# A change to a kernel

A Trainium2 kernel in raw Bass. Each change is traced through the code before it is run; then its result is given, and at the end why.

## The inputs

From the reference program:

~~~python
kernel_name = 'mk_dlrm_tower_d1_rec_r8_18cb6b'
~~~

The reference program's inputs, by name, type and shape:

~~~text
dense_ctx: float32 [2048, 16]
ids: int32 [2048, 32]
tbl_0: float32 [125000, 16]
tbl_1: float32 [12500, 16]
tbl_2: float32 [1000, 16]
tbl_3: float32 [1000, 16]
tbl_4: float32 [12500, 16]
tbl_5: float32 [1250, 16]
tbl_6: float32 [125000, 16]
tbl_7: float32 [12500, 16]
tbl_8: float32 [1000, 16]
tbl_9: float32 [1250, 16]
tbl_10: float32 [1250, 16]
tbl_11: float32 [1000, 16]
tbl_12: float32 [1250, 16]
tbl_13: float32 [1250, 16]
tbl_14: float32 [1250, 16]
tbl_15: float32 [125000, 16]
tbl_16: float32 [1000, 16]
tbl_17: float32 [125000, 16]
tbl_18: float32 [1250, 16]
tbl_19: float32 [12500, 16]
tbl_20: float32 [12500, 16]
tbl_21: float32 [1000, 16]
tbl_22: float32 [1000, 16]
tbl_23: float32 [12500, 16]
tbl_24: float32 [125000, 16]
tbl_25: float32 [12500, 16]
tbl_26: float32 [1250, 16]
tbl_27: float32 [1250, 16]
tbl_28: float32 [1000, 16]
tbl_29: float32 [125000, 16]
tbl_30: float32 [1000, 16]
tbl_31: float32 [12500, 16]
W_top1: float32 [208, 512]
b_top1: float32 [512]
W_top2: float32 [512, 256]
b_top2: float32 [256]
W_top3: float32 [256, 1]
L0_rec_W0: float32 [32, 32, 64]
L0_rec_W1: float32 [32, 64, 64]
L0_rec_W2: float32 [32, 64, 64]
~~~

## The kernel

This version passes the check below. Lines that stand in the diff are not repeated here, as marked.

~~~python
from contextlib import ExitStack
import concourse.bass as bass
import numpy as np
from concourse import mybir
FP32 = mybir.dt.float32
F32R = mybir.dt.float32r
I32 = mybir.dt.int32
U32 = mybir.dt.uint32
ACT = mybir.ActivationFunctionType
ALU = mybir.AluOpType
AX = mybir.AxisListType
B, M, D, K = 2048, 32, 16, 64
NB = 128
BT = B // NB
BLK = 512
PAIRS = B * D // (2 * BLK)
H1, H2 = 512, 256
# ... lines 18 to 41 stand in the diff
def within(x, low, high):
    return not is_int(x) or low <= x <= high
class Step:
    def __init__(self, c, k):
        self.c, self.k = c, k
# ... lines 47 to 55 stand in the diff
        return (STEP0 + self.k + d) % 2
    def tile_parity(self, d=0):
        return ((STEP0 + self.k + d) // 2) % 2
    def at(self, d):
        if is_int(self.s):
            return peeled(self.s + d) if 0 <= self.s + d <= LAST else None
# ... lines 62 to 101 stand in the diff
    for s in range(STEP0):
        one_step(None, peeled(s))
    with eng.Fori(0, LOOPS) as c:
        for k in range(UNROLL):
            one_step(c, Step(c, k))
    for s in range(STEP0 + UNROLL * LOOPS, LAST + 1):
        one_step(None, peeled(s))
def tower(nc, dense, ids, tables, w_top1, b_top1, w_top2, b_top2, w_top3, w0, w1, w2,
          sel_rows, sel_sums, identity, out):
    with ExitStack() as ctx:
        def sb(name, shape, dt=FP32):
            return ctx.enter_context(nc.sbuf_tensor(name, shape, dt))
        def pb(name, shape):
            return ctx.enter_context(nc.psum_tensor(name, shape, FP32))
# ... lines 116 to 121 stand in the diff
        wk = {1: sb("w1s", [128, NT, K]), 2: sb("w2s", [128, NT, K])}
        wt_a = sb("wt_a", [128, H1])
        wt_b = sb("wt_b", [128, H1])
        wt_c = sb("wt_c", [ND + 1, H1])
        wt2 = sb("wt2", [128, H1 // 128, H2])
        wt3 = sb("wt3", [128, H2 // 128])
        bt2 = sb("bt2", [128, H2 // 128])
        idx = [sb(f"idx{i}", [128, M], I32) for i in range(2)]
# ... lines 130 to 140 stand in the diff
        dense_now = sb("dense_now", [ND + 1, NB])
        z2 = sb("z2", [128, 2, BLK])
        z = {1: [mixed[0:64, i * BLK:(i + 1) * BLK] for i in range(2)], 2: [z2[:, i, :] for i in range(2)]}
        zh23 = sb("zh23", [128, 2, 2 * NB])
        zh = {1: mixed[0:64, 2 * BLK:2 * BLK + 2 * NB], 2: zh23[:, 0, :], 3: zh23[:, 1, :]}
# ... lines 146 to 163 stand in the diff
        exch = pb("exch", [128, BLK])
        s_ids = [sem(f"ids_loaded{i}") for i in range(2)]
        s_const = sem("consts_loaded")
        s_w0 = sem("w0_loaded")
        s_w12 = sem("w12_loaded")
        s_wtop = sem("wtop_loaded")
        s_gather = sem("gathered")
        s_go = sem("gather_may_start")
        s_sel = sem("selectors_ready")
        s_ones = sem("ones_ready")
        s_prep = sem("w0_steps")
        s_u = sem("u_ready")
        s_dtr = sem("dense_transposed")
        s_dt = sem("dense_t_ready")
        s_high = sem("high_ready")
        s_low = sem("low_ready")
        s_ev = sem("event_ready")
        s_taken = sem("event_taken")
        s_l0 = sem("l0_tile_done")
# ... lines 183 to 189 stand in the diff
        s_half = sem("z_halved")
        s_zr = sem("z_reduced")
# ... lines 192 to 197 stand in the diff
                t, p = s // 4, 32 * (s % 4)
                for lo, hi, wrap in ((0, M - s, 0), (M - s, M, M)):
                    if hi == lo:
                        continue
                    first = lo * M + lo + s - wrap
                    n = hi - lo
                    yield (w0_mh[p + lo:p + hi, t, :], w0_flat[first:first + (M + 1) * (n - 1) + 1:M + 1, :])
                    if 0 < s < M // 2:
                        first = (lo + s - wrap) * M + lo
                        yield (w0_hm[p + lo:p + hi, t, :],
                               w0_flat[first:first + (M + 1) * (n - 1) + 1:M + 1, :])
        W0_DMAS = len(list(w0_pieces())) + 2
        block = ctx.enter_context(nc.Block())
        @block.sync
        def _(sp):
            def load_ids(b, par):
                sp.dma_start(idx[par][:, :], ids[bass.ds(b * NB, NB), :]).then_inc(s_ids[par], 16)
            load_ids(0, 0)
            load_ids(1, 1)
            sp.dma_start(dense_in[:, :, 0:ND], dense.rearrange("(t p) f -> p t f", p=NB)).then_inc(s_const, 16)
            sp.dma_start(ident[:, :], identity).then_inc(s_const, 16)
            sp.dma_start(rows_raw[:, :, :], sel_rows).then_inc(s_const, 16)
            sp.dma_start(sums_raw[:, :, :], sel_sums).then_inc(s_const, 16)
            for l, w in ((1, w1), (2, w2)):
                for mi in range(2):
                    sp.dma_start(wk[l][64 * mi:64 * mi + 64, :, :],
                                 w.rearrange("(i two) h k -> two h i k", two=2)[mi]).then_inc(s_w12, 16)
            sp.dma_start(wt_a[:, :], w_top1[0:2 * K, :]).then_inc(s_wtop, 16)
            for h in range(2):
                sp.dma_start(wt_b[64 * h:64 * h + 64, :], w_top1[2 * K:3 * K, :]).then_inc(s_wtop, 16)
            sp.dma_start(wt_c[0:ND, :], w_top1[3 * K:3 * K + ND, :]).then_inc(s_wtop, 16)
            sp.dma_start(wt_c[ND:ND + 1, :], b_top1.rearrange("(a n) -> a n", a=1)).then_inc(s_wtop, 16)
            sp.dma_start(wt2[:, :, :], w_top2.rearrange("(k p) n -> p k n", p=128)).then_inc(s_wtop, 16)
            sp.dma_start(wt3[:, :], w_top3.rearrange("(k p) n -> p (k n)", p=128),
                         allow_slow_non_contiguous=True).then_inc(s_wtop, 16)
            sp.dma_start(bt2[:, :], b_top2.rearrange("(k p) -> p k", p=128),
                         allow_slow_non_contiguous=True).then_inc(s_wtop, 16)
            sp.wait_ge(s_gather, 16 * M)
            load_ids(2, 0)
            def tile_traffic(b, par, load):
                if load:
                    sp.wait_ge(s_gather, 16 * M * (b + 2))
                    load_ids(b + 3, 1 - par)
                sp.wait_ge(s_y, b + 1)
                sp.dma_start(out.rearrange("b one -> one b")[:, bass.ds(b * NB, NB)], y[:, bass.ds(b * NB, NB)])\
                    .then_inc(s_out, 16)
            with sp.Fori(0, BT - 4, 2) as b:
                tile_traffic(b, 0, True)
                tile_traffic(b + 1, 1, True)
            for b in range(BT - 4, BT):
                tile_traffic(b, b % 2, b + 3 < BT)
            sp.wait_ge(s_out, 16 * BT)
        @block.gpsimd
        def _(pool):
            def gather(b, par, nth, lo, hi):
                if lo == 0:
                    pool.wait_ge(s_ids[par], 16 * nth)
                    if not is_int(b) or b > 0:
                        pool.wait_ge(s_low, b)
                        pool.wait_ge(s_high, b)
                pool.sem_inc(s_go, 1)
                for m in range(lo, hi):
                    pool.indirect_dma_start(
                        emb[:, m, :], None, tables[m],
                        bass.IndirectOffsetOnAxis(ap=idx[par][:, m:m + 1].bitcast(U32), axis=0)
# ... lines 263 to 269 stand in the diff
                        pool.wait_ge(s_half, 3 * (b - 1))
                    pool.tensor_tensor(z[l][tp], a_half, b_half, ALU.add).then_inc(s_z[l], 1)
                else:
                    pool.wait_ge(s_z[l], pair)
                    pool.tensor_tensor(z[l][tp], z[l][tp], a_half, ALU.add).then_inc(s_zm[l], 1)
                    pool.wait_ge(s_zm[l], b + 1)
                    pool.tensor_tensor(z[l][tp], z[l][tp], b_half, ALU.add).then_inc(s_z[l], 1)
            def z_reduce(b, tp):
                pool.wait_ge(s_x[3], 2 * b + 2)
                pool.tensor_tensor(x3[0][:, :], x3[0][:, :], x3[1][:, :], ALU.add).then_inc(s_z[3], 1)
                pool.wait_ge(s_z[1], 2 * b + 2)
                pool.wait_ge(s_z[2], 2 * b + 2)
                pool.wait_ge(s_z[3], b + 1)
                for l, zl in ((1, z[1][tp]), (2, z[2][tp]), (3, x3[0])):
                    pool.tensor_tensor(zh[l], zl[:, 0:2 * NB], zl[:, 2 * NB:4 * NB], ALU.add).then_inc(s_half, 1)
                pool.wait_ge(s_half, 3 * b + 3)
                pool.tensor_tensor(zr12[:, :], zh[2][:, 0:NB], zh[2][:, NB:2 * NB], ALU.add).then_inc(s_zr, 1)
                pool.tensor_tensor(zr3[:, :], zh[3][:, 0:NB], zh[3][:, NB:2 * NB], ALU.add).then_inc(s_zr, 1)
                pool.wait_ge(s_zr, 3 * b + 2)
                pool.tensor_tensor(zr12[0:64, :], zh[1][:, 0:NB], zh[1][:, NB:2 * NB], ALU.add).then_inc(s_zr, 1)
                pool.wait_ge(s_zr, 3 * b + 3)
            pool.memset(dense_in[:, :, ND:ND + 1], 1.0).then_inc(s_ones, 1)
            gather(0, 0, 1, 0, M)
            gather(1, 1, 1, 0, M // 2)
            z_of_layer(1, 0, 0, 0, 0)
            def one_step(c, st):
                s, b = st.s, st.b
                if st.odd:
                    if within(b, 1, BT):
                        z_reduce(b - 1, st.tile_parity(-2))
# ... lines 300 to 309 stand in the diff
                    z_of_layer(2, s, st.pair_parity(0), st.tile_parity(), b)
            run_steps(pool, one_step)
            pool.wait_ge(s_y, BT - 1)
            z_reduce(BT - 1, (BT - 1) % 2)
        @block.scalar
        def _(act):
            for dst, src in w0_pieces():
                act.dma_start(dst, src).then_inc(s_w0, 16)
            act.dma_start(w0_rows[:, :, :], w0).then_inc(s_w0, 16)
            act.dma_start(w0_cols[:, :, :], w0.rearrange("m h k -> h m k")).then_inc(s_w0, 16)
            def split_high(b):
                act.wait_ge(s_gather, 16 * M * (b + 1))
                nc.scalar.copy(parts[:, :, :, 0, :],
                               emb[:, :, :].rearrange("p m d -> p d m").unsqueeze(2)
# ... lines 324 to 330 stand in the diff
                    act.wait_ge(s_l0, SHIFT_TILES * pair + t - 1)
# ... lines 332 to 362 stand in the diff
                act.wait_ge(s_ev, e + 1)
                if n == 0:
                    nc.scalar.activation(h1[:, :, :], exch[:, :].rearrange("p (m b) -> p m b", b=NB),
                                         ACT.Relu).then_inc(s_taken, 1)
                elif n == 1:
                    for j in range(H2 // 128):
                        last = nc.scalar.activation(h2[:, j, :], exch[:, j * NB:(j + 1) * NB], ACT.Relu,
                                                    bias=bt2[:, j:j + 1])
                    last.then_inc(s_taken, 1)
                else:
                    nc.scalar.copy(y[:, bass.ds(b * NB, NB)], exch[0:1, 0:NB]).then_inc(s_taken, 1)
                    act.wait_ge(s_taken, e + 1)
                    act.sem_inc(s_y, 1)
            split_high(0)
            for n in range(PREP):
                prep_event(n, n, 0)
# ... lines 379 to 384 stand in the diff
                s, b, e = st.s, st.b, st.event
                for slot in range(SLOTS):
                    if st.odd and slot in PREP_SLOT and within(b, 0, BT - 2):
                        prep_event(e, PREP_SLOT[slot], st.tile_parity(2))
                        e = e + 1
# ... lines 390 to 402 stand in the diff
                        evacuate(1, st, 0)
                    if slot == X1_SLOT and within(s, 0, PAIRS - 2):
# ... lines 405 to 418 stand in the diff
        def _(dve):
# ... lines 420 to 425 stand in the diff
            nc.vector.tensor_reduce(w0_sum[:, 1, :], w0_cols[:, :, :].rearrange("p h k -> p k h"), AX.X,
                                    ALU.add).then_inc(s_prep, 1)
            dve.wait_ge(s_prep, 2)
            nc.vector.tensor_tensor(w0_sum[:, 2, :], w0_sum[:, 0, :], w0_sum[:, 1, :], ALU.add).then_inc(s_prep, 1)
            dve.wait_ge(s_prep, 3)
            nc.vector.scalar_tensor_tensor(out=w0_hm[0:M, 0, :], in0=w0_mh[0:M, 0, :], scalar=3.0,
                                           in1=w0_sum[:, 2, :], op0=ALU.mult, op1=ALU.subtract).then_inc(s_prep, 1)
            dve.wait_ge(s_prep, 4)
            nc.vector.tensor_tensor(w0_pair[:, :, :], w0_mh[:, 0:4, :], w0_hm[:, :, :], ALU.add).then_inc(s_prep, 1)
# ... lines 435 to 443 stand in the diff
                                        emb[:, :, :].rearrange("p m d -> p d m").unsqueeze(2)
# ... lines 445 to 533 stand in the diff
                for j in range(H2 // 128):
                    for k in range(H1 // 128):
                        last = mm(exch[:, j * NB:(j + 1) * NB], wt2[:, k, j * 128:(j + 1) * 128], h1[:, k, :],
                                  start=k == 0, stop=k == H1 // 128 - 1)
                last.then_inc(s_ev, 1)
            def mlp3(e):
                exchange(e)
                for k in range(H2 // 128):
                    last = mm(exch[0:1, 0:NB], wt3[:, k:k + 1], h2[:, k, :], start=k == 0, stop=k == H2 // 128 - 1)
                last.then_inc(s_ev, 1)
            pe.wait_ge(s_const, 16 * 4)
            pe.wait_ge(s_ones, 1)
            for b in range(BT):
# ... lines 547 to 572 stand in the diff
                    if slot in SQ_SLOT and within(s, 0, PAIRS - 2):
                        if first_square is None:
# ... lines 575 to 583 stand in the diff
                            mlp2(e)
                            e = e + 1
                        if slot == MLP3_SLOT:
                            mlp3(e)
                            e = e + 1
# ... lines 589 to 604 stand in the diff
    import numpy as _np
    import concourse.bacc as _bacc
    from concourse import mybir as _mybir
    from concourse.bass_utils import run_bass_kernel_spmd as _run
    nc = _bacc.Bacc("TRN2", target_bir_lowering=False, num_devices=1)
    arrays = {}
    def dram(name, a):
        a = _np.ascontiguousarray(a)
        arrays[f"in_{name}"] = a
        return nc.dram_tensor(f"in_{name}", a.shape, _mybir.dt.from_np(a.dtype), kind="ExternalInput").ap()
    args = {n: dram(n, inputs[n]) for n in inputs}
    p = _np.arange(128)[:, None, None]
    j = _np.arange(NT // 2)[None, :, None]
    q = _np.arange(128)[None, None, :]
    sel_rows = (p % M == 4 * j + 2 * (p // 64) + q // 64).astype(_np.float32)
    p, t = p[:64], _np.arange(SHIFT_TILES)[None, :, None]
    shift = 4 * t + q // M
    sel_sums = ((p % M == q % M) | (p % M == (q % M + shift) % M)).astype(_np.float32)
    out = nc.dram_tensor("out_0", (B, 1), FP32, kind="ExternalOutput").ap()
    tower(nc, args["dense_ctx"], args["ids"], [args[f"tbl_{f}"] for f in range(M)],
          args["W_top1"], args["b_top1"], args["W_top2"], args["b_top2"], args["W_top3"],
          args["L0_rec_W0"], args["L0_rec_W1"], args["L0_rec_W2"],
          dram("sel_rows", sel_rows), dram("sel_sums", sel_sums),
          dram("identity", _np.eye(128, dtype=_np.float32)), out)
    r = _run(nc, [arrays], core_ids=[0])
    return r.results[0]["out_0"]
~~~

## The check

Each version is built for the chip and then run in the instruction-level simulator with its race detector on. The run must end, and the outputs must be finite and agree with the reference within bounds. A version can fail by a data race, a semaphore race, a deadlock, NaN or inf, wrong values, a read of memory that it has not written, or a refusal by the build. The simulator fills memory that was never written with NaN and refuses most reads of bytes that still belong to an earlier tile. The race detector takes semaphore waits and drains, with what follows from them, as order. Queue order serves between TensorE's matmuls and transposes, except in the row-tile case below; on another engine it does not order a compute instruction's write after an earlier compute instruction's read, whatever the distance. It also counts as data races, when nothing orders them, two engines on one PSUM bank and 32-partition quadrant, reads included; two matmuls from different row tiles of one tiling mode into one bank and quadrant; and two Pool instructions in which different Q7 cores both read or both write the same 16 partitions, the cores being counted from each operand's start partition. A wait on an engine's compute instruction covers its earlier compute instructions. Most reads of SBUF or PSUM bytes last written under another tensor's name are refused, padding included.

## Change 1, to the kernel above

~~~diff
--- before.py
+++ after.py
@@ -18,24 +18,29 @@
 ND = 16
 SHIFT_TILES = 5
 NT = M * K // 128
-HALF = NT // 2
-DIRECT = 2
-KEPT = HALF - DIRECT
-RING = 8
+DOUBLE = 6
+SINGLE = NT - DOUBLE
+BANKS = 4
+PRODS = 4
+BEHIND, AHEAD = 2, 2
 PREP = D * NB // BLK
 SQUARES = 2 * SHIFT_TILES
 MLP = 3
 STEP0, UNROLL, LOOPS = 3, 4, 6
 LAST = PAIRS
-ORDER = [(1, 0), (1, 1)] + [x for j in range(HALF - 2) for x in ((2, j), (1, j + 2))] + [(2, HALF - 2), (2, HALF - 1)]
-SLOTS = 2 * len(ORDER)
+LEAD = 4
+SEQUENCE = {1: list(range(NT)), 2: list(range(DOUBLE, NT)) + list(range(DOUBLE))}
+ORDER = ([(1, t) for t in SEQUENCE[1][:LEAD]]
+         + [x for a, b in zip(SEQUENCE[2][:NT - LEAD], SEQUENCE[1][LEAD:]) for x in ((2, a), (1, b))]
+         + [(2, t) for t in SEQUENCE[2][NT - LEAD:]])
+SLOTS = len(ORDER)
 PREP_SLOT = {1 + e: e for e in range(PREP)}
-SQ_SLOT = {5 + 2 * n: (n // 2, n % 2) for n in range(SQUARES)}
-L0_SLOT = {9 + 4 * t: t for t in range(SHIFT_TILES)}
-MLP1_SLOT = {24 + m: m for m in range(4)}
-DENSE_SLOT, MLP2_SLOT, MLP3_SLOT = 20, 29, 31
-X3_SLOT, X2_SLOT, X1_SLOT = 2, 30, 26
-KEEP_LAG = 0
+SQ_SLOT = {6 + 2 * n: (n // 2, n % 2) for n in range(SQUARES)}
+L0_SLOT = {10 + 4 * t: t for t in range(SHIFT_TILES)}
+MLP1_SLOT = {0: (0, 1), 1: (2, 3)}
+MLP2_SLOT, MLP3_SLOT = 3, 5
+X3_SLOT, X1_SLOT, X2_SLOT = 2, 27, 30
+DENSE_SLOT = 20
 SPLIT_HIGH_SLOT, SPLIT_LOW_SLOT = 22, 25
 def is_int(x):
     return isinstance(x, int)
@@ -47,9 +52,11 @@
         self.s = UNROLL * c + (STEP0 + k)
         self.b = 2 * c + (STEP0 + k) // 2
         self.odd = (STEP0 + k) % 2
-        first = is_int(self.s) and self.s < 2
-        per = PREP + MLP + 2 * SQUARES
-        self.event = self.b * per + PREP + SQUARES + (self.odd * SQUARES) - (0 if first else MLP)
+        evens = self.b + self.odd
+        mlps = max(evens - 2, 0) if is_int(evens) else evens - 2
+        self.event = (self.b + 1) * (PREP + SQUARES) + evens * SQUARES + mlps * MLP
+        if is_int(self.s) and self.s == LAST:
+            self.event -= PREP + SQUARES
     def of_parity(self, d):
         return self.c + ((STEP0 + self.k) // 2 + d) // 2 + 1
     def pair_parity(self, d):
@@ -62,40 +69,24 @@
         return Step(self.c, self.k + d)
     def has(self, layer):
         return within(self.s, 0, PAIRS - 1) if layer == 1 else within(self.s, 1, LAST)
-    def quad(self, pos):
-        d, pos = pos // len(ORDER), pos % len(ORDER)
+    def unit(self, pos):
+        d, pos = pos // SLOTS, pos % SLOTS
         step = self.at(d) if d else self
-        return Quad(step, pos) if step and step.has(ORDER[pos][0]) else None
-class Quad:
+        return Unit(step, pos) if step and step.has(ORDER[pos][0]) else None
+class Unit:
     def __init__(self, step, pos):
-        self.step, self.pos = step, pos
-        self.layer, self.j = ORDER[pos]
+        self.step = step
+        self.layer, self.tile = ORDER[pos]
         d = 0 if self.layer == 1 else -1
         self.pair, self.pp, self.tp = step.s + d, step.pair_parity(d), step.tile_parity(d)
-        self.kept = self.layer == 1 and self.j >= DIRECT
-        self.wide = self.layer == 1 or self.j < DIRECT
+        self.first = self.tile == SEQUENCE[self.layer][0]
+        self.last = self.tile == SEQUENCE[self.layer][-1]
         s = step.s
-        before = [ORDER[p] for p in range(pos) if step.has(ORDER[p][0])]
-        n_wide = sum(l == 1 or j < DIRECT for l, j in before)
-        first = is_int(s) and s == 0
-        self.index = (0 if first else 2 * HALF * s - HALF) + len(before)
-        self.wide_index = (0 if first else (HALF + DIRECT) * s - DIRECT) + n_wide
-        self.buf = n_wide % 2 if self.wide else 2
-        phase = (STEP0 + step.k + d) % UNROLL
-        self.slot = (KEPT * phase + self.j - DIRECT) % RING
-        self.kept_index = KEPT * self.pair + (self.j - DIRECT)
-    def earlier(self, wide, n=1):
-        p = self.pos
-        while n:
-            p -= 1
-            if p < -len(ORDER):
-                return None
-            q = self.step.quad(p)
-            if q and q.wide == wide:
-                n -= 1
-        return q
-def units(n):
-    return 2 * n
+        before = sum(step.has(layer) for layer, _ in ORDER[:pos])
+        self.index = (0 if is_int(s) and s == 0 else 2 * NT * s - NT) + before
+        self.buf = before % PRODS
+        self.place = self.tile - DOUBLE if self.tile >= DOUBLE else SINGLE + DOUBLE * self.pp + self.tile
+        self.rows = NT * self.pair + self.tile
 def peeled(s):
     return Step((s - STEP0) // UNROLL, (s - STEP0) % UNROLL)
 def run_steps(eng, one_step):
@@ -116,6 +107,7 @@
         def sem(name):
             return ctx.enter_context(nc.semaphore(name))
         ident = sb("ident", [128, 128])
+        ident_r = sb("ident_r", [128, 128], F32R)
         rows = sb("rows", [128, NT // 2, 128], F32R)
         sums = sb("sums", [64, SHIFT_TILES, 128], F32R)
         u = sb("u", [128, SHIFT_TILES, K])
@@ -130,11 +122,11 @@
         emb = sb("emb", [128, M, D])
         parts = sb("parts", [128, D, 2, 2, M], F32R)
         x0 = [sb(f"x0_{i}", [128, D * NB], F32R) for i in range(2)]
-        sq = [[sb(f"sq{i}{h}", [128, BLK]) for h in "ab"] for i in range(2)]
-        xk = {l: [[sb(f"x{l}_{i}{h}", [128, BLK]) for h in "ab"] for i in range(2)] for l in (1, 2)}
+        sq = [sb(f"sq{i}", [128, 2, BLK]) for i in range(2)]
+        xk = {l: [sb(f"x{l}_{i}", [128, 2, BLK]) for i in range(2)] for l in (1, 2)}
         x3 = [sb(f"x3_{i}", [128, BLK]) for i in range(2)]
-        prod = sb("prod", [128, 3, 2, 2, BLK])
-        kept = sb("kept", [128, RING, 2, 2, BLK])
+        prod = sb("prod", [128, PRODS, 2, BLK])
+        kept = sb("kept", [128, SINGLE + 2 * DOUBLE, 2, BLK])
         mixed = sb("mixed", [128, B])
         dense_t = mixed[64:64 + ND + 1, :]
         y = mixed[96:97, :]
@@ -146,18 +138,18 @@
         zr12, zr3 = sb("zr12", [128, NB]), sb("zr3", [128, NB])
         h1 = sb("h1", [128, H1 // 128, NB])
         h2 = sb("h2", [128, H2 // 128, NB])
-        def stage(slot, p, shape):
+        def stage(place, p, shape):
             n = int(np.prod(shape))
-            flat = kept[0:p, slot, :, :, :].rearrange("p h r n -> p (h r n)")[:, 0:n]
-            return flat if len(shape) == 1 else flat.rearrange("p (a b) -> p a b", b=shape[1])
+            flat = kept[0:p, place:place + 2, :, :].rearrange("p s h n -> p (s h n)")[:, 0:n]
+            return flat.rearrange("p (a b) -> p a b", b=shape[1])
         rows_raw = stage(0, 128, (NT // 2, 128))
         sums_raw = stage(1, 64, (SHIFT_TILES, 128))
         w0_mh = stage(2, 128, (SHIFT_TILES, K))
         w0_hm = stage(3, 128, (4, K))
         w0_pair = stage(4, 128, (4, K))
         w0_rows = stage(5, M, (M, K))
-        w0_cols = stage(6, M, (M, K))
-        dense_in = stage(7, 128, (BT, ND + 1))
+        w0_cols = stage(7, M, (M, K))
+        dense_in = stage(9, 128, (BT, ND + 1))
         w0_sum = sb("w0_sum", [M, 3, K])
         wide = pb("wide", [128, 2, 2, BLK])
         acc = [pb(f"acc{l}", [128, BLK]) for l in range(3)]
@@ -183,7 +175,7 @@
         s_wide = sem("wide_ready")
         s_prod = sem("prod_ready")
         s_keep = sem("rows_kept")
-        s_quad = sem("quad_done")
+        s_unit = sem("unit_done")
         s_x = {1: sem("x1_ready"), 2: sem("x2_ready"), 3: sem("x3_ready")}
         s_zm = {1: sem("z1_second"), 2: sem("z2_second")}
         s_z = {1: sem("z1_summed"), 2: sem("z2_summed"), 3: sem("z3_summed")}
@@ -192,6 +184,11 @@
         s_dense = sem("dense_now_ready")
         s_y = sem("y_ready")
         s_out = sem("out_stored")
+        def bank(e):
+            if not (is_int(e) and e < PREP + SQUARES):
+                return exch[:, :]
+            n = e % (BANKS + 1)
+            return wide[:, n // 2, n % 2, :] if n < BANKS else exch[:, :]
         w0_flat = w0.rearrange("m h k -> (m h) k")
         def w0_pieces():
             for s in range(M // 2 + 1):
@@ -263,7 +260,7 @@
                     ).then_inc(s_gather, 16)
             def z_of_layer(l, pair, pp, tp, b):
                 p = 64 * l
-                a_half, b_half = xk[l][pp][0][0:p, :], xk[l][pp][1][0:p, :]
+                a_half, b_half = xk[l][pp][0:p, 0, :], xk[l][pp][0:p, 1, :]
                 pool.wait_ge(s_x[l], pair + 1)
                 if pp == 0:
                     if not is_int(b) or b >= 2:
@@ -300,10 +297,10 @@
                     if within(b, 0, BT - 3):
                         gather(b + 2, st.tile_parity(), st.of_parity(2), 0, M // 2)
                 else:
+                    if within(b, 0, BT - 2):
+                        gather(b + 1, st.tile_parity(2), None, M // 2, M)
                     if within(b, 2, BT):
                         pool.wait_ge(s_y, b - 1)
-                    if within(b, 0, BT - 2):
-                        gather(b + 1, st.tile_parity(2), None, M // 2, M)
                 if within(s, 0, PAIRS - 2):
                     z_of_layer(1, s + 1, st.pair_parity(1), st.tile_parity(1), b + st.odd)
                 if within(s, 0, PAIRS - 1):
@@ -324,7 +321,7 @@
                                .to_broadcast([128, D, 2, M])).then_inc(s_high, 1)
             def prep_event(e, n, tp):
                 act.wait_ge(s_ev, e + 1)
-                nc.scalar.copy(x0[tp][:, n * BLK:(n + 1) * BLK], exch[:, :]).then_inc(s_taken, 1)
+                nc.scalar.copy(x0[tp][:, n * BLK:(n + 1) * BLK], bank(e)).then_inc(s_taken, 1)
             def square_event(e, t, half, pair):
                 p = 128 if t < SHIFT_TILES - 1 else 32
                 if t >= 2:
@@ -332,31 +329,35 @@
                 elif not is_int(pair) or pair > 0:
                     act.wait_ge(s_l0, SHIFT_TILES * pair - t)
                 act.wait_ge(s_ev, e + 1)
-                nc.scalar.activation(sq[t % 2][half][0:p, :], exch[0:p, :], ACT.Square).then_inc(s_taken, 1)
+                nc.scalar.activation(sq[t % 2][0:p, half, :], bank(e)[0:p, :], ACT.Square).then_inc(s_taken, 1)
             def evacuate(layer, st, d):
                 nxt, pair, pp = layer + 1, st.s + d, st.pair_parity(d)
                 if layer == 0:
                     act.wait_ge(s_l0, SHIFT_TILES * (pair + 1))
                 else:
-                    last = (st if layer == 1 else st.at(-1)).quad(ORDER.index((layer, HALF - 1)))
-                    act.wait_ge(s_quad, last.index + 1)
+                    last = (st if layer == 1 else st.at(-1)).unit(ORDER.index((layer, SEQUENCE[layer][-1])))
+                    act.wait_ge(s_unit, last.index + 1)
                 if nxt == 3:
                     if pp == 0 and not (is_int(pair) and pair < 2):
                         act.wait_ge(s_half, 3 * (st.b - 1))
                     nc.scalar.activation(x3[pp][:, :], acc[2][:, :], ACT.Relu).then_inc(s_x[3], 1)
                     return
                 if not is_int(pair) or pair >= 2:
-                    user = st.at(-1).quad(ORDER.index((nxt, HALF - 1)))
-                    act.wait_ge(s_prod, units(user.index + 1))
+                    user = st.at(-1).unit(ORDER.index((nxt, SEQUENCE[nxt][-1])))
+                    act.wait_ge(s_prod, user.index + 1)
                     act.wait_ge(s_z[nxt], pair - 1)
                 for half in range(2):
                     for copy in range(2):
-                        last = nc.scalar.activation(xk[nxt][pp][half][64 * copy:64 * copy + 64, :],
+                        last = nc.scalar.activation(xk[nxt][pp][64 * copy:64 * copy + 64, half, :],
                                                     acc[layer][64 * half:64 * half + 64, :], ACT.Relu)
                 last.then_inc(s_x[nxt], 1)
-            def keep_rows(q, half):
-                act.wait_ge(s_prod, units(q.index) + half + 1)
-                nc.scalar.copy(kept[:, q.slot, half, :, :], wide[:, half, :, :]).then_inc(s_keep, 1)
+            def keep_rows(q):
+                step = q.step if q.tile >= DOUBLE else q.step.at(-1)
+                reader = step and step.unit(ORDER.index((2, q.tile)))
+                if reader:
+                    act.wait_ge(s_prod, reader.index + 1)
+                act.wait_ge(s_wide, q.rows + 1)
+                nc.scalar.copy(kept[:, q.place, :, :], wide[:, q.tile % 2, :, :]).then_inc(s_keep, 1)
             def pick_dense(b):
                 nc.scalar.copy(dense_now[:, :], dense_t[:, bass.ds(b * NB, NB)]).then_inc(s_dense, 1)
             def mlp_event(e, n, b):
@@ -379,6 +380,8 @@
             for t in range(SHIFT_TILES):
                 for half in range(2):
                     square_event(PREP + 2 * t + half, t, half, 0)
+            for i in range(AHEAD):
+                keep_rows(peeled(0).unit(i))
             evacuate(0, peeled(0), 0)
             act.wait_ge(s_wtop, 16 * 8)
             def one_step(c, st):
@@ -390,13 +393,13 @@
                     if slot in SQ_SLOT and within(s, 0, PAIRS - 2):
                         square_event(e, *SQ_SLOT[slot], s + 1)
                         e = e + 1
-                    if st.odd and within(b, 1, BT):
-                        if slot == DENSE_SLOT:
-                            pick_dense(b - 1)
+                    if not st.odd and within(b, 2, BT):
                         n = {max(MLP1_SLOT): 0, MLP2_SLOT: 1, MLP3_SLOT: 2}.get(slot)
                         if n is not None:
-                            mlp_event(e, n, b - 1)
+                            mlp_event(e, n, b - 2)
                             e = e + 1
+                    if slot == DENSE_SLOT and st.odd and within(b, 1, BT):
+                        pick_dense(b - 1)
                     if slot == X3_SLOT and within(s, 2, LAST):
                         evacuate(2, st, -2)
                     if slot == X2_SLOT and within(s, 0, PAIRS - 1):
@@ -405,14 +408,14 @@
                         evacuate(0, st, 1)
                     if slot == SPLIT_HIGH_SLOT and not st.odd and within(b, 0, BT - 2):
                         split_high(b + 1)
-                    done = st.quad((slot - KEEP_LAG) // 2)
-                    if done and done.kept:
-                        keep_rows(done, (slot - KEEP_LAG) % 2)
+                    ahead = st.unit(slot + AHEAD)
+                    if ahead and ahead.layer == 1:
+                        keep_rows(ahead)
             run_steps(act, one_step)
-            act.wait_ge(s_quad, 2 * HALF * PAIRS)
+            act.wait_ge(s_unit, 2 * NT * PAIRS)
             nc.scalar.activation(x3[1][:, :], acc[2][:, :], ACT.Relu).then_inc(s_x[3], 1)
             pick_dense(BT - 1)
-            e = peeled(PAIRS - 1).event + MLP
+            e = peeled(LAST).event + MLP
             for n in range(MLP):
                 mlp_event(e + n, n, BT - 1)
         @block.vector
@@ -420,6 +423,10 @@
             dve.wait_ge(s_const, 16 * 4)
             nc.vector.tensor_copy(rows[:, :, :], rows_raw[:, :, :]).then_inc(s_sel, 1)
             nc.vector.tensor_copy(sums[:, :, :], sums_raw[:, :, :]).then_inc(s_sel, 1)
+            nc.vector.tensor_copy(ident_r[:, :], ident[:, :]).then_inc(s_sel, 1)
+            dve.wait_ge(s_dtr, 1)
+            nc.vector.tensor_copy(dense_t, wide[0:ND + 1, :, :, :].rearrange("p a b c -> p (a b c)"))\
+                .then_inc(s_dt, 1)
             dve.wait_ge(s_w0, 16 * W0_DMAS)
             nc.vector.tensor_reduce(w0_sum[:, 0, :], w0_rows[:, :, :].rearrange("p h k -> p k h"), AX.X,
                                     ALU.add).then_inc(s_prep, 1)
@@ -435,9 +442,6 @@
             dve.wait_ge(s_prep, 5)
             nc.vector.tensor_scalar(u[:, 0:4, :], w0_pair[:, :, :], 0.5, None, ALU.mult).then_inc(s_u, 1)
             nc.vector.tensor_scalar(u[0:M, 4, :], w0_mh[0:M, 4, :], 0.5, None, ALU.mult).then_inc(s_u, 1)
-            dve.wait_ge(s_dtr, 1)
-            nc.vector.tensor_copy(dense_t, wide[0:ND + 1, :, :, :].rearrange("p a b c -> p (a b c)"))\
-                .then_inc(s_dt, 1)
             def split_low(b):
                 dve.wait_ge(s_high, b + 1)
                 nc.vector.tensor_tensor(parts[:, :, :, 1, :],
@@ -445,89 +449,81 @@
                                         .to_broadcast([128, D, 2, M]),
                                         parts[:, :, :, 0, :].bitcast(FP32), ALU.subtract).then_inc(s_low, 1)
             split_low(0)
-            def products(q, half):
-                if q.j == 0 and half == 0:
+            def products(q):
+                if q.first:
                     dve.wait_ge(s_x[q.layer], q.pair + 1)
-                last = q.earlier(q.wide, 2 if q.wide else 1)
-                if half == 0 and last:
-                    dve.wait_ge(s_quad, last.index + 1)
-                if q.wide:
-                    dve.wait_ge(s_wide, units(q.wide_index) + half + 1)
-                    source = wide[:, half, :, :]
-                else:
-                    dve.wait_ge(s_keep, units(q.kept_index) + half + 1)
-                    source = kept[:, q.slot, half, :, :]
-                nc.vector.tensor_tensor(prod[:, q.buf, half, :, :], source,
-                                        xk[q.layer][q.pp][half][:, :].unsqueeze(1)
-                                        .to_broadcast([128, 2, BLK]), ALU.mult).then_inc(s_prod, 1)
+                if q.layer == 1:
+                    dve.wait_ge(s_keep, q.rows + 1)
+                if not is_int(q.index) or q.index >= PRODS:
+                    dve.wait_ge(s_unit, q.index - PRODS + 1)
+                nc.vector.tensor_tensor(prod[:, q.buf, :, :], kept[:, q.place, :, :],
+                                        xk[q.layer][q.pp][:, :, :], ALU.mult).then_inc(s_prod, 1)
             def one_step(c, st):
                 for slot in range(SLOTS):
                     if slot == SPLIT_LOW_SLOT and not st.odd and within(st.b, 0, BT - 2):
                         split_low(st.b + 1)
-                    q = st.quad(slot // 2)
+                    q = st.unit(slot)
                     if q:
-                        products(q, slot % 2)
+                        products(q)
             run_steps(dve, one_step)
         @block.tensor
         def _(pe):
             mm = nc.tensor.matmul
             def exchange(e):
-                if not (is_int(e) and e == 0):
+                if not is_int(e) or e >= PREP + SQUARES:
                     pe.wait_ge(s_taken, e)
+                elif e > BANKS:
+                    pe.wait_ge(s_taken, e - BANKS)
             def prep_event(e, n, tp, b):
                 exchange(e)
                 if n == 0:
                     pe.wait_ge(s_low, b + 1)
                 for i in range(4):
-                    last = nc.tensor.transpose(
-                        exch[:, i * NB:(i + 1) * NB],
-                        parts[:, 4 * n + i, :, :, :].rearrange("p a b m -> p (a b m)").bitcast(FP32), ident[:, :])
+                    last = mm(bank(e)[:, i * NB:(i + 1) * NB],
+                              parts[:, 4 * n + i, :, :, :].rearrange("p a b m -> p (a b m)"), ident_r[:, :],
+                              start=True, stop=True)
                 last.then_inc(s_ev, 1)
             def square_event(e, t, half, pp, tp):
                 exchange(e)
                 c = pp * 2 * BLK + half * BLK
-                mm(exch[:, :], sums[:, t, :], x0[tp][0:64, c:c + BLK], start=True, stop=True).then_inc(s_ev, 1)
+                mm(bank(e), sums[:, t, :], x0[tp][0:64, c:c + BLK], start=True, stop=True).then_inc(s_ev, 1)
             def l0_tile(e_b, t, pair):
                 p = 128 if t < SHIFT_TILES - 1 else M
                 pe.wait_ge(s_taken, e_b + 1)
                 if t == 0 and not (is_int(pair) and pair == 0):
                     pe.wait_ge(s_x[1], pair)
                 for half in range(2):
-                    last = mm(acc[0][64 * half:64 * half + 64, :], u[0:p, t, :], sq[t % 2][half][0:p, :],
+                    last = mm(acc[0][64 * half:64 * half + 64, :], u[0:p, t, :], sq[t % 2][0:p, half, :],
                               start=t == 0, stop=t == SHIFT_TILES - 1)
                 last.then_inc(s_l0, 1)
-            def repeat_rows(q, half):
-                last = q.earlier(True)
-                if last and last.kept:
-                    pe.wait_ge(s_keep, units(last.kept_index) + half + 1)
-                elif last:
-                    pe.wait_ge(s_prod, units(last.index) + half + 1)
-                c = q.pp * 2 * BLK + half * BLK
-                for r in range(2):
-                    mmi = mm(wide[:, half, r, :], rows[64 * r:64 * r + 64, q.j, :],
-                             x0[q.tp][64 * r:64 * r + 64, c:c + BLK], start=True, stop=True)
-                mmi.then_inc(s_wide, 1)
-            def contract(q, r):
-                tile = 2 * q.j + r
-                if r == 0:
-                    pe.wait_ge(s_prod, units(q.index + 1))
-                if tile == 0 and not (is_int(q.pair) and q.pair == 0):
+            def repeat_rows(q):
+                if not is_int(q.rows) or q.rows >= 2:
+                    pe.wait_ge(s_keep, q.rows - 1)
+                r = q.tile % 2
+                for half in range(2):
+                    c = q.pp * 2 * BLK + half * BLK
+                    last = mm(wide[:, r, half, :], rows[64 * r:64 * r + 64, q.tile // 2, :],
+                              x0[q.tp][64 * r:64 * r + 64, c:c + BLK], start=True, stop=True)
+                last.then_inc(s_wide, 1)
+            def contract(q):
+                pe.wait_ge(s_prod, q.index + 1)
+                if q.first and not (is_int(q.pair) and q.pair == 0):
                     pe.wait_ge(s_x[q.layer + 1], q.pair)
                 for half in range(2):
-                    last = mm(acc[q.layer][64 * half:64 * half + 64, :], wk[q.layer][:, tile, :],
-                              prod[:, q.buf, half, r, :], start=tile == 0, stop=tile == NT - 1)
-                if r == 1:
-                    last.then_inc(s_quad, 1)
-            def mlp1(e, m, b):
-                if m == 0:
+                    last = mm(acc[q.layer][64 * half:64 * half + 64, :], wk[q.layer][:, q.tile, :],
+                              prod[:, q.buf, half, :], start=q.first, stop=q.last)
+                last.then_inc(s_unit, 1)
+            def mlp1(e, chunks, b):
+                if 0 in chunks:
                     exchange(e)
                     pe.wait_ge(s_zr, 3 * (b + 1))
                     pe.wait_ge(s_dense, b + 1)
-                c = slice(m * 128, (m + 1) * 128)
-                mm(exch[:, c], wt_a[:, c], zr12[:, :], start=True, stop=False)
-                mm(exch[:, c], wt_b[:, c], zr3[:, :], start=False, stop=False)
-                last = mm(exch[:, c], wt_c[:, c], dense_now[:, :], start=False, stop=True)
-                if m == H1 // 128 - 1:
+                for m in chunks:
+                    c = slice(m * 128, (m + 1) * 128)
+                    mm(exch[:, c], wt_a[:, c], zr12[:, :], start=True, stop=False)
+                    mm(exch[:, c], wt_b[:, c], zr3[:, :], start=False, stop=False)
+                    last = mm(exch[:, c], wt_c[:, c], dense_now[:, :], start=False, stop=True)
+                if H1 // 128 - 1 in chunks:
                     last.then_inc(s_ev, 1)
             def mlp2(e):
                 exchange(e)
@@ -547,26 +543,27 @@
                 last = nc.tensor.transpose(wide[0:ND + 1, b // 8, b // 4 % 2, (b % 4) * NB:(b % 4 + 1) * NB],
                                            dense_in[:, b, :], ident[:, :])
             last.then_inc(s_dtr, 1)
+            pe.wait_ge(s_dt, 1)
+            pe.wait_ge(s_sel, 3)
             for n in range(PREP):
                 prep_event(n, n, 0, 0)
-            pe.wait_ge(s_sel, 2)
             pe.wait_ge(s_u, 2)
+            pe.wait_ge(s_taken, 2)
             for t in range(SHIFT_TILES):
                 for half in range(2):
                     square_event(PREP + 2 * t + half, t, half, 0, 0)
                 if t:
                     l0_tile(PREP + 2 * t - 1, t - 1, 0)
             l0_tile(PREP + SQUARES - 1, SHIFT_TILES - 1, 0)
-            pe.wait_ge(s_dt, 1)
-            for i in range(2):
-                repeat_rows(peeled(0).quad(0), i)
+            pe.wait_ge(s_taken, PREP + SQUARES)
+            for i in range(AHEAD):
+                repeat_rows(peeled(0).unit(i))
             pe.wait_ge(s_w12, 16 * 4)
             pe.wait_ge(s_wtop, 16 * 8)
             def one_step(c, st):
                 s, b, e = st.s, st.b, st.event
                 first_square = None
                 for slot in range(SLOTS):
-                    ahead, behind = st.quad(slot // 2 + 1), st.quad(slot // 2 - 1)
                     if st.odd and slot in PREP_SLOT and within(b, 0, BT - 2):
                         prep_event(e, PREP_SLOT[slot], st.tile_parity(2), b + 1)
                         e = e + 1
@@ -575,9 +572,9 @@
                             first_square = e
                         square_event(e, *SQ_SLOT[slot], st.pair_parity(1), st.tile_parity(1))
                         e = e + 1
-                    if st.odd and within(b, 1, BT):
+                    if not st.odd and within(b, 2, BT):
                         if slot in MLP1_SLOT:
-                            mlp1(e, MLP1_SLOT[slot], b - 1)
+                            mlp1(e, MLP1_SLOT[slot], b - 2)
                             if slot == max(MLP1_SLOT):
                                 e = e + 1
                         if slot == MLP2_SLOT:
@@ -589,16 +586,17 @@
                     if slot in L0_SLOT and within(s, 0, PAIRS - 2):
                         t = L0_SLOT[slot]
                         l0_tile(first_square + 2 * t + 1, t, s + 1)
+                    behind, ahead = st.unit(slot - BEHIND), st.unit(slot + AHEAD)
                     if behind:
-                        contract(behind, slot % 2)
-                    if ahead and ahead.wide:
-                        repeat_rows(ahead, slot % 2)
+                        contract(behind)
+                    if ahead and ahead.layer == 1:
+                        repeat_rows(ahead)
             run_steps(pe, one_step)
-            for r in range(2):
-                contract(peeled(LAST).quad(len(ORDER) - 1), r)
-            e = peeled(PAIRS - 1).event + MLP
-            for m in range(H1 // 128):
-                mlp1(e, m, BT - 1)
+            for i in range(BEHIND):
+                contract(peeled(LAST).unit(SLOTS - BEHIND + i))
+            e = peeled(LAST).event + MLP
+            for chunks in MLP1_SLOT.values():
+                mlp1(e, chunks, BT - 1)
             mlp2(e + 1)
             mlp3(e + 2)
 def kernel(**inputs):
~~~

### Trace

Step 1. Hunks in order.
- Constants: NT=16, DOUBLE=6, SINGLE=10, BANKS=4, PRODS=4, new ORDER and slot maps.
- `Step.event` recounted; `Quad` becomes `Unit` (index, buf, place, rows).
- SBUF: `ident_r` added; sq, xk, prod, kept reshaped; staging places changed.
- `s_quad` becomes `s_unit`; `bank(e)` spreads the first 14 events over the wide banks and exch.
- Pool: second-half gather moved ahead of the `s_y` wait.
- ScalarE: every layer 1 tile is copied to kept; MLP moves to even steps.
- VectorE: dense_t copied earlier; one product per tile, always from kept.
- TensorE: matmul against `ident_r` replaces transpose; prologue waits, repeat_rows, contract and MLP rewritten.

Step 2. Does SBUF fit? Bytes per partition: ident and ident_r 1024, rows 4096, sums 2560, u 1280, w1s/w2s 8192, wt_a/b/c 6144, wt2 4096, wt3 and bt2 16, idx 256, emb 2048, parts 8192, x0 16384, sq 8192, xk 16384, x3 4096, prod 16384, kept 22*4096=90112, mixed 8192, dense_now 512, z2 4096, zh23 2048, zr 1024, h1 2048, h2 1024, w0_sum 768. The sum is 209168. The Trainium skill gives about 208 KiB usable. About 3,600 bytes remain, enough for padding of the two 8-byte tensors. PSUM stays 4+3+1 banks.

Step 3. Staging. rows_raw needs 4096 B (place 0), sums_raw 2560 (1), w0_mh, w0_hm and w0_pair fit places 2, 3, 4, w0_rows 8192 (5,6), w0_cols 8192 (7,8), dense_in 1088 (9). No overlap. First kept writes for pair 0 are tiles 0..5 at places 10..15; tile 6 goes to place 0. That copy waits `s_wide`, whose matmuls follow `pe.wait_ge(s_sel, 3)`, `s_u` 2 and `s_dt` 1, so all VectorE reads of the raw data are over, and the dense transposes are earlier TensorE work.

Step 4. ORDER. Positions 0..3 are (1,0..3); position 4+2i is (2,SEQ2[i]), 5+2i is (1,4+i), i=0..11; 28..31 are (2,2..5). SLOTS=32. Step 0 has 16 units, indices 0..15; step 1 starts at 32-16=16; step 32 starts at 1008 and ends at 1023, matching the final `s_unit` wait of 1024. Bases are multiples of 4, so `before % PRODS` is index mod 4.

Step 5. Prologue events. Events 0..3 use wide, 4 exch, 5 wide bank 0 again. `pe.wait_ge(s_taken, e - BANKS)` for e=5 asks 1, so event 0 is taken. Event 13 asks 9, event 8 taken. Wide was read by VectorE for dense_t; `pe.wait_ge(s_dt, 1)` closes that. Does event 4 read x0 too early? It has no exchange wait, but reads columns 0..1023, written by prep events 0 and 1, and `pe.wait_ge(s_taken, 2)` stands before it. After 14 events `s_taken` 14 precedes repeat_rows, which also orders row tile 64 writes behind square writes from row tile 0.

Step 6. Identity matmul. parts and ident_r are both F32R; ident_r is written by a VectorE copy before `s_sel` reaches 3. Output is parts.T, fp32, 128 columns. Four start=True groups share a bank, but none accumulates afterwards, so cleared bits do no harm.

Step 7. wide. Tile parity r owns two banks, each holding one half. repeat_rows for rows=2 waits `s_keep` 1, the copy of rows 0; rows=18 waits 17. ScalarE reads the other pair of banks meanwhile. Each bank keeps one row tile.

Step 8. kept. Tile 6 (position 9) is copied at slot 7 and waits for the product of (2,6), position 4. Tile 4+i is copied at slot 3+2i, its reader at position 2i. Tiles 0..5 alternate by pp: pair 2 tile 0, copied at step 1 slot 30, waits for step 1's (2,0), position 24, which reads pair 0. Tile 5, copied at slot 5, waits for the previous step's position 31. Pairs 0 and 1 find no reader and write unused places 10..21. Layer 2 products lack a keep wait, yet VectorE already waited for that copy in the layer 1 product.

Step 9. prod and xk. Product n waits `s_unit` n-3, unit n-4 contracted. Writing x1 for pair s+1 waits for step s-1's (1,15); x2 for pair s waits for step s-1's (2,5), the last user of pair s-2. Both are the right last readers.

Step 10. acc. Layer 2 starts at tile 6 and stops at tile 5; `q.first` and `q.last` match. acc[2] of pair s-2 finishes at TensorE slot 1 of step s, is evacuated at slot 2, and the next start at slot 6 waits `s_x[3]` for s-1. acc[1] finishes at slot 29, is evacuated at slot 30. acc[0]: l0 ends slot 26, X1 is slot 27, the next l0 waits `s_x[1]`.

Step 11. Event numbers. s=0: 14. s=3: b=1, evens=2: 28+20+0=48; by hand 14 + 30 squares + 4 preps of step 1 = 48. s=4: b=2: 42+20=62, which is 48+10+4. s=32: 17*14+160+42-14=426; by hand 64 preps + 320 squares + 14 MLPs*3=42 gives 426. Preps use odd slots 1..4, MLP even slots 0..5, squares start at slot 6; both engines order them alike.

Step 12. MLP and pool. Step 2b runs tile b-2. z_reduce(b-2) runs in pool step 2b-1, and pick_dense(b-2) at its slot 20. Is zr12 overwritten early? z_reduce(b-1) is in step 2b+1, after pool's `s_y` b-1 wait in step 2b, set at that step's slot 5. dense_now is rewritten only after ScalarE's `s_ev` wait for that MLP. The moved gather touches only the second half of emb, whose first-half gather already waited for both splits of the old tile.

Step 13. Deadlock? The `s_y` wait in step 2b needs ScalarE slots 0..5, which need `s_half` only from pool step 2b-1. Gather ids for tile b+2 need SP past `s_y` b-1, also set in step 2b, ahead of pool step 2b+1. TensorE slot k needs product k-2, which needs copy k-2 made at ScalarE slot k-4, from rows made at TensorE slot k-4. Square t of ScalarE waits l0 t-2 at slot 2+4t, before slot 6+4t. No cycle.

Step 14. x0. Prep for tile b+1 in step 2b+1 overwrites tile b-1, last read in step 2b-1. Slots 30 and 31 read the new tile after the square events have waited for all preps. parts is rewritten at slot 22, after ScalarE's `s_ev` waits.

Step 15. Tail. Step 32 contracts up to position 29; the loop after it takes 30 and 31. The final MLP starts at 429 on both engines; pool waits `s_y` 15, supplied by step 32.

Step 16. No fault found. The riskiest access is the copy into kept over rows still used by layer 2; `act.wait_ge(s_prod, reader.index + 1)` closes it. SBUF closeness is the remaining risk. The forecast is a pass.

Verdict before the run: it passes the check (chance of passing: 85 in 100).

### Result

The version passed the check.

## Why change 1 passed

A near version failed with a data race:

~~~text
RaceCondition: Single-core race (core 0)
WRITE(x0_0) without proper synchronization with prior op READ(x0_0) which is PE instruction #33, but this WRITE is only synchronized with PE instructions through #20.
Prior Instruction I-4282 :  PE Matmult wait:S[u_ready]>=2 out=[dt.float32@exch_set:[[512, 128], [1, 512]]] in=[dt.float32r@x0_0_set:[[2048, 64], [1, 512]], dt.float32r@sums_set:[[640, 64], [1, 128]]] start_tensor_calc=True stop_tensor_calc=True tile_size=(64, 128) tile_position=(0, 0)  update:S[event_ready]++1
[cut]
~~~

From that version to this one:

~~~diff
--- before.py
+++ after.py
@@ -549,4 +549,5 @@
                 prep_event(n, n, 0, 0)
             pe.wait_ge(s_u, 2)
+            pe.wait_ge(s_taken, 2)
             for t in range(SHIFT_TILES):
                 for half in range(2):
~~~

The weak place is the first square event. It is event 4, so `bank(e)` gives it the unused `exch`, and `elif e > BANKS:` is false: `exchange` adds no wait. Yet it reads `x0[tp][0:64, c:c + BLK]` with c = 0, bytes that ScalarE writes in prep event 0. `s_ev` orders that copy after TensorE's transposed data, but nothing in `bank(e)` rotation orders the square after the copy. The line `pe.wait_ge(s_taken, 2)` does. Both prep copies that fill columns 0..1023 are then done, which covers both halves of pair 0. Event 5 alone would wait only for 1, the copy of columns 0..511, while it reads 512..1023.

The near version lacks just that line. Its message names a Matmult into `exch` from `x0_0`, waiting only on `u_ready`, as PE instruction #33: 16 dense transposes and 16 prep matmuls come before it. The write is synchronized through #20, the 16 transposes and prep event 0's four matmuls, so it is likely the first `nc.scalar.copy(x0[tp]...` and could land after the read. The deciding rule, order only by semaphore between engines, stands in the check, which takes semaphore waits and drains as order, and in the Trainium skill's overview, which says engines run in parallel and synchronize only through semaphores. Stale input on a chip is possible; not run.

The trace in hindsight. The forecast was right. Step 5 decided it: it asked whether event 4 reads `x0` too early and closed that with `pe.wait_ge(s_taken, 2)`. One detail there is false: event 4 "reads columns 0..1023". With half 0 and c = 0 it reads 0..511; event 5 reads 512..1023. Step 16 calls the copy into kept "the riskiest access"; the near run shows the early read of `x0` to be the fragile one. The recounted figures of the other steps hold: 209168 bytes, 1024 units, events 48, 62 and 426. The pass settles the doubt about SBUF space, left open in step 16.

To carry over. When an event rotation over more PSUM banks removes per-event waits, check each event's SBUF inputs as well as its bank: the dropped wait may also have ordered a matmul's read after another engine's write.
